# A change to a kernel

A Trainium2 kernel in raw Bass. Each change is traced through the code before it is run; then its result is given, and at the end why.

## The inputs

The reference program's inputs, by name, type and shape:

~~~text
L0_attn_a_hidden_states: float32 [2, 512, 256]
L0_attn_a_x_proj_w: float32 [48, 256]
L0_attn_a_dt_proj_w: float32 [256, 16]
L0_attn_a_dt_proj_b: float32 [256]
L0_attn_a_A_log: float32 [256, 16]
L0_attn_a_D: float32 [256]
L0_attn_b_gamma: float32 [256]
L0_attn_b_Wq: float32 [256, 2048]
L0_attn_b_Wkv: float32 [256, 256]
L0_attn_b_Wo: float32 [2048, 256]
L0_ffn_gate_w: float32 [16, 256]
L0_ffn_Wg: float32 [16, 256, 128]
L0_ffn_Wu: float32 [16, 256, 128]
L0_ffn_Wd: float32 [16, 128, 256]
L0_ffn_sWg: float32 [256, 256]
L0_ffn_sWu: float32 [256, 256]
L0_ffn_sWd: float32 [256, 256]
L1_attn_a_Wq: float32 [2048, 256]
L1_attn_a_Wk: float32 [512, 256]
L1_attn_a_Wv: float32 [512, 256]
L1_attn_a_Wo: float32 [256, 2048]
L1_attn_b_wq: float32 [256, 2048]
L1_attn_b_wk: float32 [256, 2048]
L1_attn_b_wv: float32 [256, 2048]
L1_attn_b_wo: float32 [2048, 256]
L1_ffn_gate_w: float32 [64, 256]
L1_ffn_w_gate: float32 [64, 256, 176]
L1_ffn_w_up: float32 [64, 256, 176]
L1_ffn_w_down: float32 [64, 176, 256]
L1_ffn_sw_gate: float32 [256, 352]
L1_ffn_sw_up: float32 [256, 352]
L1_ffn_sw_down: float32 [352, 256]
~~~

## The kernel

This version passes the check below. Parts that the changes do not touch are left out, as marked.

~~~python
import math
import concourse.bass as bass
from concourse import mybir
F32 = mybir.dt.float32
BF16 = mybir.dt.bfloat16
F32R = mybir.dt.float32r
ALU = mybir.AluOpType
ACT = mybir.ActivationFunctionType
AX = mybir.AxisListType
P = 128
T, H = 1024, 256
SEQ = 512
NSEQ = T // SEQ
NT, NC = T // P, H // P
# ... lines 15 to 21 left out
NE1, TOP1, FF1 = 64, 6, 176
# ... lines 23 to 25 left out
NG1 = NE1 // GE
# ... lines 27 to 30 left out
        self.sem = nc.alloc_semaphore(f"{name}_{nc.next_id()}") if sem is None else sem
        self.prime = prime
class Area:
    def __init__(self, nc, low, high):
        self.nc, self.low, self.high = nc, low, high
    def take(self, name, shape, dtype, top=False):
# ... lines 37 to 39 left out
        if top:
# ... lines 41 to 46 left out
class Stage:
# ... lines 48 to 72 left out
    def joined(self, eng):
        if self.nr:
            eng.sem_inc(self.g.left[(self.nr - 1) % 2].sem, 1)
    def retire(self, pool):
        pool.wait_ge(self.g.left[self.nr % 2].sem, 5 * (self.nr // 2 + 1))
# ... lines 78 to 84 left out
def wait(eng, count, n, i=0, per=0):
    if isinstance(i, int):
# ... lines 87 to 92 left out
class Norm:
    TOTALS = {"stats": NT, "moments": NT, "rooted": NSEQ, "over": NSEQ, "normed": NT, "turned": NT * NC,
              "kept_first": NC, "kept_second": NC, "high": NC * NSEQ, "low": NC * NSEQ}
    def __init__(self, st, g, turn, after=None, gamma=None, again=False, xt=True, xt_first=True):
        self.g, self.turn, self.after, self.gamma, self.again = g, turn, after, gamma, again
# ... lines 98 to 122 left out
        g, c, cut = self.g, self.c, slice(s * NT // 2, (s + 1) * NT // 2)
# ... lines 124 to 129 left out
    def normalise(self, dve, s):
        g, c, cut = self.g, self.c, slice(s * NT // 2, (s + 1) * NT // 2)
        wait(dve, c["rooted"], s + 1)
        dve.reciprocal(g.rstd[:, cut], g.std[:, cut]).then_inc(c["over"].sem, 1)
        wait(dve, c["over"], s + 1)
        wait(dve, c["moments"], (s + 1) * NT // 2)
        for t in self.tiles(s):
            dve.tensor_scalar(g.xn[:, t, :], g.x[:, t, :], g.mv[:, t, 0:1], g.rstd[:, t:t + 1],
                              ALU.subtract, ALU.mult).then_inc(c["normed"].sem, 1)
    def turns(self, pe, s):
        g = self.g
        for c in range(NC):
            for t in self.tiles(s):
                wait(pe, self.c["normed"], t + 1)
                at = t % (NT // 2) * P
                pe.transpose(self.turn(s, c)[:, at:at + P], g.xn[:, t, c * P:(c + 1) * P], g.ident[:, :]) \
                    .then_inc(self.c["turned"].sem, 1)
    def keep(self, eng, s, c, on_vector=False):
# ... lines 148 to 153 left out
        else:
            op = eng.tensor_copy(dst, src) if gamma is None else eng.tensor_scalar(dst, src, gamma, None, ALU.mult)
# ... lines 156 to 162 left out
    def low(self, dve, s, c):
        g, cut = self.g, slice(s * SEQ, (s + 1) * SEQ)
        wait(dve, self.c["high"], s * NC + c + 1)
        src, high, dst = self.turn(s, c), g.xh[:, c, cut].bitcast(F32), g.xl[:, c, cut]
        op = dve.tensor_tensor(dst, src, high, ALU.subtract) if self.gamma is None else \
            dve.scalar_tensor_tensor(dst, src, self.gamma[:, c:c + 1], high, ALU.mult, ALU.subtract)
        op.then_inc(self.c["low"].sem, 1)
    def parts_scalar(self, act, s):
        for kept in (True, False) if self.xt_first else (False, True):
            for c in range(NC):
                if not kept:
                    self.high(act, s, c)
                elif self.xt:
                    if not self.xt_first:
                        wait(act, self.c["low"], s * NC + c + 1)
                    self.keep(act, s, c)
    def parts_vector(self, dve, s):
        for c in range(NC):
            self.low(dve, s, c)
def selective_scan(st, g, d):
    c = st.c = {n: st.count(n) for n in (
        "loaded", "projected", "rows", "split", "dt", "own", "size", "relu", "nega", "minus", "e", "lg", "over",
        "ready", "spread_b", "spread_c", "copied", "decay", "driven", "state", "read", "summed", "gated", "turned",
        "selected", "paced", "left")}
# ... lines 187 to 214 left out
    norm = Norm(st, g, lambda s, k: wide[:, k, s * SEQ:(s + 1) * SEQ], after=lambda t: (g.arrived[t // (NT // 2)], 16))
    st.after = lambda t: (c["left"], t // 2 + 1)
    st.turned_first, st.wide_last = False, True
# ... lines 218 to 228 left out
    def _(pool):
        pool.wait_ge(c["loaded"].sem, 64)
        pool.tensor_copy(pick[:, :, :], pick1[:, :].unsqueeze(2).broadcast_to([A3, HALF, P])) \
            .then_inc(c["selected"].sem, 1)
        def read(i, u):
# ... lines 234 to 236 left out
            for s in range(NSEQ):
                wait(pool, c["state"], 2 * u + s + 1, i, 4)
                pool.tensor_tensor(term[:, k, seq(s)], state[:, k, seq(s)], cs[:, k, seq(s)], ALU.mult) \
# ... lines 240 to 246 left out
    def _(pe):
        norm.turns(pe, 0)
        norm.turns(pe, 1)
# ... lines 250 to 265 left out
        def spread(i, u, n):
            for which in range(2):
# ... lines 268 to 271 left out
                for s in range(NSEQ):
                    row = 2 * i + (n + which * N_STATE)
                    at = slice(row, row + 1) if isinstance(i, int) else bass.ds(row, 1)
# ... lines 275 to 310 left out
    def _(act):
# ... lines 312 to 320 left out
        act.activation(nega[:, :, :], alog, ACT.Exp).then_inc(c["nega"].sem, 1)
        for dc in range(NC):
# ... lines 323 to 328 left out
            act.activation(e[:, dc, :], size[:, dc, :], ACT.Exp, scale=-1.0).then_inc(c["e"].sem, 1)
# ... lines 330 to 332 left out
            act.activation(size[:, dc, :], lg[:, dc, :], ACT.Exp, scale=-1.0).then_inc(c["over"].sem, 1)
        act.wait_ge(c["minus"].sem, 1)
        def decays(i, dc, n):
            u = dc * N_STATE + n
            at = slice(n, n + 1) if isinstance(i, int) else bass.ds(2 * i + n, 1)
            for s in range(NSEQ):
                wait(act, c["state"], 2 * u - 1 + s, i, 4)
                act.sem_inc(c["paced"].sem, 1)
                act.activation(decay[:, seq(s)], delta[:, dc, seq(s)], ACT.Exp, scale=nega[:, dc, at]) \
# ... lines 342 to 353 left out
    def _(dve):
# ... lines 355 to 363 left out
        def link(op):
            n[0] += 1
            op.then_inc(c["own"].sem, 1)
            dve.wait_ge(c["own"].sem, n[0])
        dve.wait_ge(c["rows"].sem, 2)
        link(dve.tensor_copy(part[:, :], rows[0:A3, :]))
        dve.tensor_copy(stack[0:HALF, :], part[0:HALF, :])
        link(dve.tensor_tensor(rest[:, :], rows[0:A3, :], part[:, :], ALU.subtract))
        link(dve.tensor_copy(part[:, :], rest[:, :]))
        dve.tensor_copy(stack[HALF:2 * HALF, :], part[HALF:2 * HALF, :])
        link(dve.tensor_tensor(rest[:, :], rest[:, :], part[:, :], ALU.subtract))
        dve.tensor_copy(stack[2 * HALF:A3, :], rest[2 * HALF:A3, :]).then_inc(c["split"].sem, 1)
        dve.wait_ge(c["nega"].sem, 1)
        dve.tensor_scalar(nega[:, :, :], nega[:, :, :], -1.0, None, ALU.mult).then_inc(c["minus"].sem, 1)
        for dc in range(NC):
            dve.wait_ge(c["e"].sem, dc + 1)
            link(dve.tensor_scalar(lost[:, dc, :], e[:, dc, :], 1.0, 1.0, ALU.add, ALU.subtract))
            link(dve.tensor_tensor(lost[:, dc, :], e[:, dc, :], lost[:, dc, :], ALU.subtract))
            dve.wait_ge(c["over"].sem, dc + 1)
            link(dve.tensor_tensor(lost[:, dc, :], lost[:, dc, :], size[:, dc, :], ALU.mult))
            link(dve.tensor_tensor(lost[:, dc, :], lost[:, dc, :], lg[:, dc, :], ALU.add))
            link(dve.tensor_tensor(delta[:, dc, :], relu[:, dc, :], lost[:, dc, :], ALU.add))
            dve.tensor_tensor(du[:, dc, :], delta[:, dc, :], g.xt[:, dc, :], ALU.mult).then_inc(c["ready"].sem, 1)
        dve.wait_ge(c["ready"].sem, NC)
        def scan(i, dc, n):
# ... lines 389 to 391 left out
            dve.tensor_tensor(drive[:, k, :], du[:, dc, :], wide[:, 0, :], ALU.mult).then_inc(c["driven"].sem, 1)
            wait(dve, c["driven"], u + 1, i, 2)
            for s in range(NSEQ):
                wait(dve, c["read"], 2 * u - 3 + s, i, 4)
                wait(dve, c["decay"], 2 * u + s + 1, i, 4)
                dve.tensor_tensor_scan(state[:, k, seq(s)], decay[:, seq(s)], drive[:, k, seq(s)], 0.0,
                                       ALU.mult, ALU.add).then_inc(c["state"].sem, 1)
        def gate(dc):
            wait(dve, c["summed"], (dc + 1) * N_STATE)
            for s in range(NSEQ):
                dve.scalar_tensor_tensor(mixed[:, dc, seq(s)], g.xt[:, dc, seq(s)], dvec[:, dc:dc + 1],
                                         acc[:, seq(s)], ALU.mult, ALU.add).then_inc(c["gated"].sem, 1)
# ... lines 404 to 412 left out
        for t in range(0, NT, 2):
            dve.wait_ge(c["turned"].sem, NT + t + 2)
            x2 = g.x[:, t:t + 2, :].rearrange("p a h -> p (a h)")
            dve.tensor_tensor(x2, x2, wide[:, t // 4, (t % 4) * H:(t % 4 + 2) * H], ALU.add) \
                .then_inc(c["left"].sem, 1)
            if t == NT // 2 - 2:
                st.next.norm.stats(dve, 0)
def mixture(st, g, d, free, prior):
# ... lines 421 to 439 left out
    score = z4.take("score", [P, NT, NE0], F32, top=True)
    left = z4.take("left", [P, NT, NE0], F32, top=True)
    top = z4.take("top", [P, NT, 8], F32, top=True)
    total = z4.take("total", [P, NT], F32, top=True)
    weight = z4.take("weight", [P, NT, NU0], F32, top=True)
# ... lines 445 to 452 left out
    st.after = after
    st.nearly = (c["added"], 2 * (UNITS - 1))
    st.turned_first, st.wide_last = True, False
    norm = st.norm = Norm(st, g, lambda s, k: g.banks[:, (6 if s else 4) + k, :], after=prior.after)
# ... lines 457 to 465 left out
    def _(pe):
        def logits(s):
# ... lines 468 to 471 left out
            elif prior.wide_last:
                wait(pe, *prior.after(NT - 1))
# ... lines 474 to 502 left out
        if not prior.turned_first:
            norm.turns(pe, 0)
# ... lines 505 to 507 left out
        for u in range(UNITS):
            if u == TURN:
                wait(pe, c["added"], 2 * (TURN - 1))
                norm.turns(pe, 1)
            if u == TURN + 1:
                logits(1)
            if u == NU0 + TURN:
                wait(pe, c["added"], 2 * (u - 1))
                st.next.norm.turns(pe, 0)
            if u == 0:
                wait(pe, *prior.after(NT - 1))
# ... lines 519 to 534 left out
    def _(act):
        def split(n):
            wait(act, full[n % 4], 16 * (n // 4 + 1))
            if n == 2:
                wait(act, *prior.after(NT - 1))
                st.joined(act)
            act.activation(w_high(n), raw[:, n % 4, :], ACT.Copy).then_inc(c["w_high"].sem, 1)
        def gates(s):
            act.wait_ge(c["logits"].sem, s + 1)
            act.activation(score[:, s * HALF:(s + 1) * HALF, :].rearrange("p t e -> p (t e)"),
                           g.banks[:, 6 - 2 * s, 0:HALF * NE0], ACT.Sigmoid).then_inc(c["gates"].sem, 1)
        if not prior.turned_first:
            norm.root(act, 0)
        split(0)
        if not prior.turned_first:
            norm.parts_scalar(act, 0)
        split(1)
        if prior.turned_first:
            act.preload_act_table(ACT.Sqrt)
        norm.root(act, 1)
        act.preload_act_table(ACT.Sigmoid)
        gates(0)
        act.preload_act_table(ACT.Silu)
        for u in range(UNITS):
# ... lines 559 to 562 left out
            act.activation(silu[:, u % 2, :], g.banks[:, 2 * (u % 2), :], ACT.Silu).then_inc(c["silu"].sem, 1)
# ... lines 564 to 566 left out
            if u == TURN:
                norm.parts_scalar(act, 1)
            if u == TURN + 1:
                gates(1)
                act.preload_act_table(ACT.Silu)
            if u == NU0 + 1:
                st.next.norm.root(act, 0)
                act.preload_act_table(ACT.Silu)
            if u == NU0 + TURN:
                st.next.norm.parts_scalar(act, 0)
    @st.gpsimd
    def _(pool):
        st.joined(pool)
        for n in range(NU0):
            wait(pool, c["w_high"], n + 1)
            pool.tensor_tensor(w_low(n), raw[:, n % 4, :], w_high(n).bitcast(F32), ALU.subtract) \
                .then_inc(c["w_low"].sem, 1)
    @st.vector
    def _(dve):
        own = [0]
        def link(op):
            own[0] += 1
            op.then_inc(c["own"].sem, 1)
            dve.wait_ge(c["own"].sem, own[0])
        def route(s):
            cut = slice(s * HALF, (s + 1) * HALF)
            dve.wait_ge(c["gates"].sem, s + 1)
            for t in norm.tiles(s):
                op = dve.max(top[:, t, :], score[:, t, :])
            link(op)
            for t in norm.tiles(s):
                op = dve.match_replace(left[:, t, :], top[:, t, :], score[:, t, :], -1.0)
            link(op)
            link(dve.scalar_tensor_tensor(left[:, cut, :], left[:, cut, :], 0.0, score[:, cut, :], ALU.is_lt, ALU.mult))
            link(dve.reduce_sum(total[:, cut], left[:, cut, :], axis=AX.X))
            link(dve.tensor_scalar(total[:, cut], total[:, cut], 1e-6, None, ALU.add))
            link(dve.reciprocal(total[:, cut], total[:, cut]))
            link(dve.tensor_scalar(total[:, cut], total[:, cut], ROUTED_SCALE, None, ALU.mult))
            link(dve.tensor_tensor(weight[:, cut, 0:NE0], left[:, cut, :],
                                   total[:, cut].unsqueeze(2).broadcast_to([P, HALF, NE0]), ALU.mult))
        def product(u):
            wait(dve, c["silu"], u + 1)
            wait(dve, c["low"], u - 1)
            dve.tensor_tensor(inner[:, u % 2, :], silu[:, u % 2, :], g.banks[:, 2 * (u % 2) + 1, :], ALU.mult) \
                .then_inc(c["prod"].sem, 1)
        def inner_low(u):
            wait(dve, c["high"], u + 1)
            dve.tensor_tensor(inner_lo[:, u % 2, :], inner[:, u % 2, :], inner_hi[:, u % 2, :].bitcast(F32),
                              ALU.subtract).then_inc(c["low"].sem, 1)
        def add(u):
            s, n = u // NU0, u % NU0
            wait(dve, c["down"], u + 1)
            for t in range(HALF):
# ... lines 620 to 622 left out
                last = dve.scalar_tensor_tensor(x, outs(u)[:, t, :], weight[:, s * HALF + t, n:n + 1], x,
                                                ALU.mult, ALU.add)
                if t % 2 == 1:
                    last.then_inc(c["added"].sem, 1)
        if not prior.turned_first:
            norm.normalise(dve, 0)
        norm.stats(dve, 1)
        if not prior.turned_first:
            norm.parts_vector(dve, 0)
# ... lines 632 to 637 left out
        for u in range(1, UNITS):
# ... lines 639 to 641 left out
            if u == TURN:
                norm.parts_vector(dve, 1)
# ... lines 644 to 649 left out
            if u == NU0 + TURN:
                st.next.norm.parts_vector(dve, 0)
        add(UNITS - 1)
def attention(st, g, d, prior, name, kv_every, window, gamma=None, again=False):
# ... lines 654 to 658 left out
    NQ = SEQ // P
# ... lines 660 to 682 left out
    c = st.c = {n: st.count(n, p) for n, p in (
        ("loaded", 0), ("wo_even", 0), ("wo_odd", 0), ("wo_high", 0), ("wo_low", 2), ("o_high", 0), ("o_low", 0),
        ("o_used", 0), ("wq_even", 0), ("wq_odd", 0), ("kv_even", 0), ("kv_odd", 0), ("ready", 0), ("turns", 0),
# ... lines 686 to 688 left out
        ("vproj", 4), ("vkept", 4), ("scores", 8), ("peak", 0), ("expd", 8), ("recip", 0), ("normed", 0), ("normed_v", 0),
        ("turned", 8), ("pt_v", 8), ("pt_a", 8), ("values", 6), ("okept", 4), ("left", 0))}
# ... lines 691 to 703 left out
    wk_lo = (z3 if PAIRED else z4).take("wk_lo", [P, KVSLOTS, NC, P], F32R, top=PAIRED)
# ... lines 705 to 710 left out
    if PAIRED:
        wv_hi = z3.take("wv_hi", [P, NC, 2 * P], F32R, top=PAIRED)
        wv_lo = z3.take("wv_lo", [P, NC, 2 * P], F32R, top=PAIRED)
    prob = z3.take("prob", [P, NSEQ, WIDTH], F32)
    pt = z3.take("pt", [P, NSEQ, NQ, PTW], F32)
    peak = z4.take("peak", [P, NSEQ, NQ], F32)
    sums = z4.take("sums", [P, NSEQ, NQ], F32)
# ... lines 718 to 721 left out
    norm = st.norm = Norm(st, g, lambda s, k: banks[:, (0 if s else 6) + k, :], after=prior.after, gamma=gamma, again=again,
                          xt=not PAIRED, xt_first=False)
    st.after = lambda t: (c["left"], t // 2 + 1)
    st.turned_first, st.wide_last = True, False
# ... lines 726 to 728 left out
    def cosed_at(i, m, r):
        if isinstance(i, int) and i * BODY + m == 0:
# ... lines 731 to 742 left out
    def value_steps(i, n):
        if not PAIRED:
            return []
        if n % 4 == 3 and (not isinstance(i, int) or i * BODY + n + 1 < UNITS):
# ... lines 747 to 749 left out
    def _(sp):
        def load(i, h):
            at = bass.ds(i * U + h, 1) if not isinstance(i, int) else slice(i * U + h, i * U + h + 1)
# ... lines 753 to 781 left out
    def _(pe):
# ... lines 783 to 828 left out
        def score(i, m, gi):
# ... lines 830 to 833 left out
            wait(pe, c["expd"], NG * (m - 1) + gi + 1, i, NG * BODY)
# ... lines 835 to 863 left out
        def sum_values(i, n):
# ... lines 865 to 873 left out
            if not VBANK:
                m = min(n + 2, UNITS - i * BODY) if isinstance(i, int) else n + 2
# ... lines 876 to 884 left out
            last.then_inc(c["values"].sem, 1)
        def out_half(u):
            t, half = u // 2, u % 2
            wait(pe, c["wo_low"], HEADS)
            wait(pe, c["o_low"], u + 1)
            to = banks[:, t // 2, (t % 2) * H:(t % 2 + 1) * H]
            for h in range(WO):
                o_hi, o_lo = high_head(u, h), o_low_half(u)[:, h, :]
                hi, lo = (w[:, half * WO + h, :] for w in (wo_hi, wo_lo))
                pe.matmul(to, o_hi, hi, start=(half == h == 0), stop=False)
                pe.matmul(to, o_hi, lo, start=False, stop=False)
                last = pe.matmul(to, o_lo, hi, start=False, stop=(half == 1 and h == WO - 1))
            last.then_inc(c["o_used"].sem, 1)
        def slot(i, n):
            static = isinstance(i, int)
# ... lines 900 to 906 stand in the diff
            if static and i == LOOPS and n == BODY - 1:
                wait(pe, c["expd"], NG * UNITS)
                out_half(0)
            for gi in range(NG):
                if live(n + 1):
                    score(i, n + 1, gi)
                if live(n):
                    turn(i, n, gi)
            for q in value_steps(i, n)[:1]:
                value_step(i, q)
            if live(n + 3):
                rope_unit(i, n + 3, 0)
                if kv(n + 3):
                    rope_unit(i, n + 3, 1)
            if live(n):
                sum_values(i, n)
            if static and i == LOOPS and n == BODY - 1:
                out_half(1)
            for q in value_steps(i, n)[1:]:
                value_step(i, q)
            if not PAIRED and live(n + 2) and kv(n + 2) and not (static and i == 0 and n == -2):
                value_unit(i, n + 2)
        if not prior.turned_first:
            norm.turns(pe, 0)
        norm.wait_parts(pe, 0)
        wait(pe, *prior.nearly)
# ... lines 933 to 938 stand in the diff
        for n in range(-2, 0):
            slot(0, n)
        with pe.Fori(0, LOOPS) as i:
            for n in range(BODY):
                slot(i, n)
        for n in range(BODY):
            slot(LOOPS, n)
        for u in range(2, 2 * NT):
            if u == 13:
                st.next.norm.turns(pe, 0)
            out_half(u)
    def o_half(u):
        return o[:, (u % 2) * WO:(u % 2 + 1) * WO, u // 2 * P:(u // 2 + 1) * P]
    def o_low_half(u):
        return o_low[:, (u % 2) * WO:(u % 2 + 1) * WO, u // 2 * P:(u // 2 + 1) * P]
# ... lines 954 to 965 left out
    def head_at(i, h):
        return bass.ds(i * U + h, 1) if not isinstance(i, int) else slice(i * U + h, i * U + h + 1)
# ... lines 968 to 988 left out
    def _(act):
        for n in ("swapped", "part_high", "expd", "pt_a", "okept", "vkept", "wq_high", "wk_high", "wv_high"):
# ... lines 991 to 1005 left out
        def swap_halves(i, m, which):
            r = before(m, "rope") + which
            wait(act, c["proj"], r + 1, i, per_rope)
            wait(act, c["rotated"], r - 1, i, per_rope)
            act.activation(swap[0:P // 2, r % 2, :], p_bank[r % 2][P // 2:P, :], ACT.Copy)
            act.activation(swap[P // 2:P, r % 2, :], p_bank[r % 2][0:P // 2, :], ACT.Copy) \
                .then_inc(c["swapped"].sem, 1)
# ... lines 1013 to 1029 left out
        def exps(i, m, gi):
            s = m % NSEQ
            wait(act, c["peak"], NG * m + gi + 1, i, NG * BODY)
            wait(act, c["turned"], NG * (m - 2) + gi + 1, i, NG * BODY)
            for t in groups[gi]:
                n = len(keys[t]) * P
                last = act.activation(prob[:, s, cols[t]:cols[t] + n], s_bank[gi][:, psum_col[t]:psum_col[t] + n],
                                      ACT.Exp, bias=peak[:, s, t:t + 1], accum_out=sums[:, s, t:t + 1])
            last.then_inc(c["expd"].sem, 1)
        def slot(i, n):
            static = isinstance(i, int)
# ... lines 1041 to 1057 left out
            if live(n + 3):
                swap_halves(i, n + 3, 0)
                if kv(n + 3):
                    swap_halves(i, n + 3, 1)
# ... lines 1062 to 1074 left out
                act.activation(v[:, m % NSEQ].rearrange("p t n -> p (t n)"), v_bank, ACT.Copy) \
                    .then_inc(c["vkept"].sem, 1)
        def o_high(u):
            wait(act, c["proj"], before(BODY, "rope") + LOOPS * per_rope)
            wait(act, c["okept"], UNITS // 2 + 1 if u == 0 else UNITS - 1 if u < NT else UNITS)
            wait(act, c["o_used"], u - 1)
            act.activation(high_half(u), o_half(u).rearrange("p (a h) n -> p a h n", a=2), ACT.Copy) \
                .then_inc(c["o_high"].sem, 1)
        if not prior.turned_first:
            norm.root(act, 0)
        st.joined(act)
        weights_high(0, 0)
        if not prior.turned_first:
            norm.parts_scalar(act, 0)
        if prior.turned_first:
# ... lines 1090 to 1102 stand in the diff
            for n in range(BODY):
                slot(i, n)
        for n in range(BODY):
            slot(LOOPS, n)
            if n in (BODY - 3, BODY - 2):
                o_high(n - (BODY - 3))
        for u in range(2, 2 * NT):
            o_high(u)
            if u == 11:
                st.next.norm.root(act, 0)
            if u == 14:
                st.next.norm.parts_scalar(act, 0)
    @st.vector
    def _(dve):
        if not prior.turned_first:
            norm.normalise(dve, 0)
        norm.stats(dve, 1)
        if not prior.turned_first:
            norm.parts_vector(dve, 0)
        st.joined(dve)
        dve.wait_ge(c["loaded"].sem, 48)
        dve.tensor_scalar(mask[:, :, :], mask1[:, :, :], NEG, None, ALU.mult) \
# ... lines 1125 to 1127 left out
        def peaks(i, m, gi):
            s = m % NSEQ
            wait(dve, c["scores"], NG * m + gi + 1, i, NG * BODY)
            wait(dve, c["expd"], NG * (m - 2) + gi + 1, i, NG * BODY)
            for t in groups[gi]:
                last = dve.reduce_max(peak[:, s, t:t + 1],
                                      s_bank[gi][:, psum_col[t]:psum_col[t] + len(keys[t]) * P],
                                      axis=AX.X, negate=True)
            last.then_inc(c["peak"].sem, 1)
        def recips(i, m, gi):
            s = m % NSEQ
            wait(dve, c["expd"], NG * m + gi + 1, i, NG * BODY)
            cut = slice(groups[gi][0], groups[gi][-1] + 1)
            dve.reciprocal(recip[:, s, cut], sums[:, s, cut]).then_inc(c["recip"].sem, 1)
        def rope_low(i, m, which):
# ... lines 1143 to 1146 left out
            dve.tensor_tensor(lo[:, s, :], cosed_at(i, m, r), hi[:, s, :].bitcast(F32), ALU.subtract) \
                .then_inc(c["part_low"].sem, 1)
        def rotate(i, m, which):
# ... lines 1150 to 1152 left out
            dve.tensor_tensor(cosed_at(i, m, r), p_bank[r % 2], ropes[:, which, 0, :], ALU.mult) \
                .then_inc(c["cosed"].sem, 1)
            dve.tensor_tensor(swap[:, r % 2, :], swap[:, r % 2, :], ropes[:, which, 1, :], ALU.mult) \
                .then_inc(c["sined"].sem, 1)
        def slot(i, n):
            static = isinstance(i, int)
# ... lines 1159 to 1167 left out
            if live(n + 1):
# ... lines 1169 to 1171 left out
                for t in groups[-1]:
                    row = prob[:, s, cols[t]:cols[t] + len(keys[t]) * P]
                    last = dve.tensor_scalar(row, row, recip[:, s, t:t + 1], None, ALU.mult)
# ... lines 1175 to 1180 left out
                rotate(i, n + 3, 0)
                if kv(n + 3):
                    rotate(i, n + 3, 1)
            if n % NSEQ == 0 and live(n + 4):
                out_low(i, n + 4)
        def out_low(i, m):
            h = m // NSEQ
            wait(dve, c["wo_high"], h + 1, i, U)
            dve.tensor_tensor(wo_lo[:, head_at(i, h), :], wo[:, h % 2:h % 2 + 1, :],
                              wo_hi[:, head_at(i, h), :].bitcast(F32), ALU.subtract).then_inc(c["wo_low"].sem, 1)
        def o_low(u):
            wait(dve, c["o_high"], u + 1)
            half = o_half(u).rearrange("p (a h) n -> p a h n", a=2)
            to = o_low_half(u).rearrange("p (a h) n -> p a h n", a=2)
            dve.tensor_tensor(to, half, high_half(u).bitcast(F32), ALU.subtract).then_inc(c["o_low"].sem, 1)
# ... lines 1196 to 1203 stand in the diff
            for n in range(BODY):
                slot(i, n)
        for n in range(BODY):
            slot(LOOPS, n)
            if n in (BODY - 3, BODY - 2):
                o_low(n - (BODY - 3))
        def add_out(pair):
            dve.wait_ge(c["o_used"].sem, 4 * (pair + 1))
            x2 = g.x[:, 2 * pair:2 * pair + 2, :].rearrange("p a h -> p (a h)")
            dve.tensor_tensor(x2, x2, banks[:, pair, :], ALU.add).then_inc(c["left"].sem, 1)
        for u in range(2, 2 * NT):
            o_low(u)
            if u >= 5 and u % 4 == 1:
                add_out(u // 4 - 1)
            if u == 9:
# ... lines 1219 to 1221 left out
            if u == 15:
                st.next.norm.parts_vector(dve, 0)
        add_out(NT // 2 - 1)
    @st.gpsimd
    def _(pool):
        for n in ("rotated", "wq_low", "wk_low", "wv_low"):
            pool.sem_inc(c[n].sem, c[n].prime)
        def weights_low(i, m):
            h = m // NSEQ
            wait(pool, c["wq_high"], h + 1, i, U)
            pool.tensor_tensor(wq_lo[:, h % 2], wq[:, h % 2], wq_hi[:, h % 2].bitcast(F32), ALU.subtract) \
                .then_inc(c["wq_low"].sem, 1)
            if has_kv(m) and (kv_every < HEADS or m == 0):
# ... lines 1235 to 1237 left out
                pool.tensor_tensor(wk_lo[:, k], wkv[:, k, 0], wk_hi[:, k].bitcast(F32), ALU.subtract) \
                    .then_inc(c["wk_low"].sem, 1)
        def norms(i, m, gi):
            s = m % NSEQ
            wait(pool, c["recip"], NG * m + gi + 1, i, NG * BODY)
            pool.sem_inc(c["turns"].sem, 1)
            for t in groups[gi]:
                part = prob[:, s, cols[t]:cols[t] + len(keys[t]) * P]
                last = pool.tensor_scalar(part, part, recip[:, s, t:t + 1], None, ALU.mult)
            last.then_inc(c["normed"].sem, 1)
        def value_weights_low(i, h):
# ... lines 1249 to 1251 left out
            pool.tensor_tensor(wv_lo[:, :, cut], wkv[:, k, 1], wv_hi[:, :, cut].bitcast(F32), ALU.subtract) \
# ... lines 1253 to 1259 left out
        def slot(i, n):
            static = isinstance(i, int)
# ... lines 1262 to 1268 left out
            if PAIRED and n % 4 in (1, 2) and live(n + 4 - n % 4):
                value_weights_low(i, (n + 4) // 2 if n % 4 == 2 else (n + 3) // 2)
            if live(n + 3):
                rotated(i, n + 3, 0)
                if kv(n + 3):
                    rotated(i, n + 3, 1)
        st.joined(pool)
        weights_low(0, 0)
        for n in range(-3, 0):
            slot(0, n)
        with pool.Fori(0, LOOPS) as i:
            for n in range(BODY):
                slot(i, n)
        for n in range(BODY):
            slot(LOOPS, n)
def capacity_mixture(st, g, d, prior, free, opened, out=None):
    c = st.c = {n: st.count(n, p) for n, p in (
        ("loaded", 0), ("own_v", 0), ("logits", 0), ("shared_w", 0), ("peak", 0), ("expd", 0), ("masked", 0),
        ("places", 0), ("sparts", 0), ("routed", 0), ("sinner", 0), ("ssilu", 0), ("sprod", 0), ("shigh", 0), ("slow", 0),
        ("sw_high", 0), ("sw_low", 0), ("xpart", 0), ("xrest", 0),
        ("gu_first", 0), ("gu_second", 0), ("gu_third", 0), ("gu_fourth", 0),
        ("d_first", 0), ("d_second", 0), ("d_third", 0), ("d_fourth", 0),
        ("picked", 4), ("paired", 4), ("gathered", 4), ("weighed", 4), ("buffered", 4), ("sloted", 4), ("spread0", 4), ("spread1", 4),
        ("kept0", 4), ("kept1", 4), ("inner", 4), ("silu", 4), ("acted", 4), ("turned", 4), ("moved", 4),
        ("down", 4), ("split", 4), ("summed", 4), ("chain", 0), ("parted", 0), ("added", 0), ("stored", 0))}
    gu_full, d_full = ([c[f"{w}_{n}"] for n in ("first", "second", "third", "fourth")] for w in ("gu", "d"))
    SENTINEL, FLOOR = 3e38, -3e38
    HT = NT // NSEQ
    BODY = 4
    HALF = BODY // 2
    LOOPS = NG1 // BODY - 1
    z1, z2, z3, z4 = st.areas()
    wgu, wd = [], []
    for area in (z3, z3, z1, z1):
        wgu.append(area.take("wgu", [P, GE, NC, 2 * FF1], F32))
        wd.append(area.take("wd", [HF1, GE, 2, H], F32))
    router = z3.take("router", [P, NC, NE1], F32)
    ranks1 = z3.take("ranks", [P, 2 * P], F32)
    ranks = z3.take("ranks_b", [P, 2 * P], BF16)
    slot1 = z3.take("slot1", [P, CAP], F32)
    own = z3.take("own", [P, GE * 3], F32)
    peak = z3.take("peak", [P, NT], F32)
    sums = z3.take("sums", [P, NT], F32)
    wtmp = z3.take("wtmp", [P, 2, GE * 3], F32)
    wslot = z3.take("wslot", [P, 2], F32)
    top = z3.take("top", [P, NT, 8], F32)
    maskb = z3.take("maskb", [P, NT, NE1], BF16)
    ahead = z3.take("ahead", [P, NT, NE1], BF16)
    score = z1.take("score", [P, NT, NE1 + 2], F32)
    left = z1.take("left", [P, NT, NE1 + 2], F32)
    place = z1.take("place", [P, NT, NE1], F32)
    wrest = z1.take("wrest", [P, NT, NE1], F32)
    wpart = z1.take("wpart", [P, NT, NE1], BF16)
    wparts = z1.take("wparts", [P, NT, NE1, 3], BF16)
# ... lines 1323 to 1350 left out
    norm = st.norm = Norm(st, g, lambda s, k: banks[:, (2 if s else 0) + k, :], after=prior.after)
    st.after = lambda t: (c["added"], t // 2 + 1)
    st.nearly = (c["added"], 1)
    st.turned_first, st.wide_last = False, False
    wparts_g = wparts[:, :, :, :].rearrange("p t (n e) c -> p t n (e c)", e=GE)
    b_sh = g.banks[:, 0:4, :]
    @st.sync
    def _(sp):
# ... lines 1359 to 1364 left out
        def load(i, k):
            at = bass.ds(BODY * i + k, 1) if not isinstance(i, int) else slice(BODY * i + k, BODY * i + k + 1)
# ... lines 1367 to 1369 left out
            if isinstance(i, int):
# ... lines 1371 to 1386 left out
    def live(i, m):
        return not isinstance(i, int) or 0 <= i * BODY + m < NG1
    @st.tensor
    def _(pe):
        for n in ("inner", "down", "gathered", "weighed", "spread0", "spread1", "turned", "summed"):
            pe.sem_inc(c[n].sem, c[n].prime)
        def logits(s):
            norm.wait_xt(pe, s)
            for t in norm.tiles(s):
                for kc in range(NC):
                    last = pe.matmul(banks[:, s, t % HT * NE1:(t % HT + 1) * NE1], g.xt[:, kc, t * P:(t + 1) * P],
                                     router[:, kc, :], start=(kc == 0), stop=(kc == NC - 1))
            last.then_inc(c["logits"].sem, 1)
        def count_places():
            pe.wait_ge(c["masked"].sem, 1)
            for t in range(NT):
                pe.matmul(banks[:, 2, t * NE1:(t + 1) * NE1], ranks[:, 0:P], maskb[:, t, :], start=True, stop=False)
                last = pe.matmul(banks[:, 2, t * NE1:(t + 1) * NE1], ranks[:, P:], ahead[:, t, :],
# ... lines 1405 to 1421 left out
        pe.wait_ge(c["sw_low"].sem, 1)
        shared(0)
        wait(pe, *prior.after(NT - 1))
        st.joined(pe)
        norm.turns(pe, 1)
# ... lines 1427 to 1435 left out
        pe.wait_ge(c["sw_low"].sem, 2)
# ... lines 1437 to 1443 left out
                pe.matmul(acc[:, t, :], shin_hi[:, j, cut], shd_lo[:, j, :], start=False, stop=True,
                          skip_group_check=True)
                pe.matmul(acc[:, t, :], shin_lo[:, j, cut], shd_hi[:, j, :], start=False, stop=True,
                          skip_group_check=True)
        pe.wait_ge(c["parted"].sem, 1)
        def gather(i, q):
            wait(pe, c["paired"], 2 * q + 2, i, BODY)
            wait(pe, c["buffered"], q, i, HALF)
            for hc in range(NC):
                for t in range(NT):
                    for part in (x_hi, x_lo):
                        last = pe.matmul(b_gather[:, hc * 2 * P:(hc + 1) * 2 * P], part[:, t, hc * P:(hc + 1) * P],
                                         pair[:, t, :], start=(t == 0 and part is x_hi),
                                         stop=(t == NT - 1 and part is x_lo))
            last.then_inc(c["gathered"].sem, 1)
        def weigh(i, m):
            k = m % 2
            wait(pe, c["sloted"], m, i, BODY)
            at = bass.ds(BODY * i + m, 1) if not isinstance(i, int) else slice(BODY * i + m, BODY * i + m + 1)
            for t in range(NT):
                last = pe.matmul(b_weight, pick[:, k, t, :], wparts_g[:, t, at, :].rearrange("p o w -> p (o w)"),
                                 start=(t == 0), stop=(t == NT - 1))
            last.then_inc(c["weighed"].sem, 1)
        def spread(i, m, half):
            k = m % 2
            if half == 0:
                wait(pe, c["picked"], m + 1, i, BODY)
            wait(pe, c["kept1" if half == 0 else "kept0"], m + half, i, BODY)
            for j in range(4):
                t = 4 * half + j
                last = pe.matmul(b_spread[:, j * P:(j + 1) * P], pick[:, k, t, :], g.identb[:, :],
                                 start=True, stop=True)
            last.then_inc(c[f"spread{half}"].sem, 1)
        def inner(i, n):
            k = n % 2
            wait(pe, gu_full[n % BODY], 16 * (n // BODY) + 16, i, 16)
# ... lines 1480 to 1503 left out
        def sum_up(i, n):
# ... lines 1505 to 1508 left out
            for t in range(NT):
# ... lines 1510 to 1512 left out
                if isinstance(i, int) and i == LOOPS and n == BODY - 1 and t == NT // 2 - 1:
# ... lines 1514 to 1540 left out
    def _(act):
        for n in ("buffered", "silu", "moved", "kept1"):
            act.sem_inc(c[n].sem, c[n].prime)
        def shared_silu(n):
            act.wait_ge(c["sinner"].sem, n + 1)
            wait(act, c["sprod"], n - 1)
            act.activation(shsilu[:, n % 2, :], b_sh[:, (n % 2) * 2, :], ACT.Silu).then_inc(c["ssilu"].sem, 1)
        def shared_high(n):
            s, j = n // NSH, n % NSH
            act.wait_ge(c["sprod"].sem, n + 1)
            act.activation(shin_hi[:, j, s * SEQ:(s + 1) * SEQ], shinner[:, n % 2, :], ACT.Copy) \
                .then_inc(c["shigh"].sem, 1)
        st.joined(act)
        norm.root(act, 1)
        shared_silu(0)
        norm.parts_scalar(act, 1)
# ... lines 1557 to 1570 stand in the diff
                wait(act, c["acted"], n, i, BODY)
                act.activation(silu[:, :], b_inner[:, 0:FF1], ACT.Silu).then_inc(c["silu"].sem, 1)
            if n % 2 == 1 and live(i, n + 1):
                q = (n + 1) // 2
                wait(act, c["gathered"], q + 1, i, HALF)
                wait(act, c["inner"], n + 1, i, BODY)
                act.activation(buf[:, :, :].rearrange("p c s -> p (c s)"), b_gather, ACT.Copy) \
                    .then_inc(c["buffered"].sem, 1)
            if live(i, n):
                wait(act, c["turned"], n + 1, i, BODY)
                wait(act, c["down"], n, i, BODY)
                act.activation(actt[:, :, :].rearrange("p c s -> p (c s)"), b_turn, ACT.Copy) \
                    .then_inc(c["moved"].sem, 1)
                m = n + BODY - 1
                if live(i, m) and (not isinstance(i, int) or i * BODY + m >= BODY):
                    at = bass.ds(BODY * i + m, 1) if not isinstance(i, int) else slice(BODY * i + m, BODY * i + m + 1)
# ... lines 1587 to 1601 left out
        if st.next:
            act.preload_act_table(ACT.Sqrt)
    @st.gpsimd
    def _(pool):
        st.joined(pool)
        pool.wait_ge(c["shared_w"].sem, 32)
        for n, (w, hi, lo) in enumerate(((shgu, shgu_hi, shgu_lo), (shd, shd_hi, shd_lo))):
            w, hi, lo = (a[tuple([slice(None)] * len(a.shape))] for a in (w, hi, lo))
            pool.tensor_copy(hi, w).then_inc(c["sw_high"].sem, 1)
            pool.wait_ge(c["sw_high"].sem, n + 1)
            pool.tensor_tensor(lo, w, hi.bitcast(F32), ALU.subtract).then_inc(c["sw_low"].sem, 1)
        for n in range(NSH * NSEQ):
# ... lines 1614 to 1616 left out
            pool.tensor_tensor(shin_lo[:, j, cut], shinner[:, n % 2, :], shin_hi[:, j, cut].bitcast(F32),
                               ALU.subtract).then_inc(c["slow"].sem, 1)
    @st.vector
    def _(dve):
# ... lines 1621 to 1623 left out
        def link(op):
            done[0] += 1
            op.then_inc(c["own_v"].sem, 1)
            dve.wait_ge(c["own_v"].sem, done[0])
        norm.stats(dve, 1)
        st.joined(dve)
        def shared_product(n):
            dve.wait_ge(c["ssilu"].sem, n + 1)
            wait(dve, c["slow"], n - 1)
            dve.tensor_tensor(shinner[:, n % 2, :], shsilu[:, n % 2, :],
                              b_sh[:, (n % 2) * 2 + 1, :], ALU.mult).then_inc(c["sprod"].sem, 1)
        dve.memset(score[:, :, NE1:], SENTINEL)
        dve.memset(ahead[:, 0, :], 0.0)
        dve.wait_ge(c["loaded"].sem, 64)
        dve.tensor_copy(ranks[:, :], ranks1[:, :])
        def choose(s):
            cut, bank = slice(s * HT, (s + 1) * HT), banks[:, s, 0:HT * NE1].rearrange("p (t e) -> p t e", e=NE1)
            dve.wait_ge(c["logits"].sem, s + 1)
            link(dve.tensor_copy(score[:, cut, 0:NE1], bank))
# ... lines 1643 to 1652 stand in the diff
            link(op)
            link(dve.tensor_scalar(maskb[:, cut, :], left[:, cut, 0:NE1], FLOOR / 2, None, ALU.is_lt))
        def count_ahead(first, beyond):
            for t in range(first, beyond):
                op = dve.tensor_tensor(ahead[:, t, :], ahead[:, t - 1, :], maskb[:, t - 1, :], ALU.add)
                if t < NT - 1:
                    link(op)
            if beyond == NT:
                op.then_inc(c["masked"].sem, 1)
        norm.normalise(dve, 1)
        norm.wait_xn(dve)
        shared_product(0)
        choose(0)
        norm.parts_vector(dve, 1)
        count_ahead(1, HT + 1)
# ... lines 1668 to 1688 stand in the diff
            link(dve.tensor_tensor(wrest[:, :, :], wrest[:, :, :], wpart[:, :, :], ALU.subtract))
            link(dve.tensor_copy(wpart[:, :, :], wrest[:, :, :]))
            dve.tensor_copy(wparts[:, :, :, 1], wpart[:, :, :])
            link(dve.tensor_tensor(wrest[:, :, :], wrest[:, :, :], wpart[:, :, :], ALU.subtract))
            link(dve.tensor_copy(wparts[:, :, :, 2], wrest[:, :, :]))
        def rest_of_tokens():
            dve.wait_ge(c["xpart"].sem, 1)
            dve.tensor_tensor(x_lo[:, :, :], g.xn[:, :, :], x_hi[:, :, :].bitcast(F32), ALU.subtract) \
                .then_inc(c["xrest"].sem, 1)
            dve.wait_ge(c["xrest"].sem, 1)
            dve.sem_inc(c["parted"].sem, 1)
        def picks(i, m):
            wait(dve, c["spread1"], m - 1, i, BODY)
            at = bass.ds((BODY * i + m) * GE, GE) if not isinstance(i, int) \
                else slice((BODY * i + m) * GE, (BODY * i + m + 1) * GE)
            dve.tensor_tensor(pick[:, m % 2].rearrange("p t (e s) -> p t e s", s=CAP),
                              place[:, :, at].unsqueeze(3).broadcast_to([P, NT, GE, CAP]),
                              slot1[:, :].unsqueeze(1).unsqueeze(1).broadcast_to([P, NT, GE, CAP]),
                              ALU.is_equal).then_inc(c["picked"].sem, 1)
        def pairs(i, q, half):
            if half == 0:
                wait(dve, c["gathered"], q, i, HALF)
            at = bass.ds((BODY * i + 2 * q) * GE, 2 * GE) if not isinstance(i, int) \
                else slice((BODY * i + 2 * q) * GE, (BODY * i + 2 * q + 2) * GE)
            cut = slice(half * NT // 2, (half + 1) * NT // 2)
            dve.tensor_tensor(pair[:, cut, :].rearrange("p t (e s) -> p t e s", s=CAP),
                              place[:, cut, at].unsqueeze(3).broadcast_to([P, NT // 2, 2 * GE, CAP]),
                              slot1[:, :].unsqueeze(1).unsqueeze(1)
                              .broadcast_to([P, NT // 2, 2 * GE, CAP]), ALU.is_equal).then_inc(c["paired"].sem, 1)
        def slot(i, n):
            if n % 2 == 0 and live(i, n + 2):
                pairs(i, (n + 2) // 2, 0)
            if live(i, n):
                wait(dve, c["silu"], n + 1, i, BODY)
                wait(dve, c["turned"], n, i, BODY)
                dve.tensor_tensor(acted[:, :], silu[:, :], b_inner[:, FF1:2 * FF1], ALU.mult) \
                    .then_inc(c["acted"].sem, 1)
            if live(i, n + 1):
# ... lines 1727 to 1732 left out
                dve.tensor_tensor_reduce(out=wtmp[:, m % 2, :], in0=b_weight, in1=own[:, :], scale=1.0, scalar=0.0,
                                         op0=ALU.mult, op1=ALU.add, accum_out=wslot[:, m % 2:m % 2 + 1]) \
                    .then_inc(c["sloted"].sem, 1)
            if live(i, n + 2):
                picks(i, n + 2)
            if live(i, n):
                k = n % 2
                wait(dve, c["down"], n + 1, i, BODY)
                wait(dve, c["sloted"], n + 1, i, BODY)
                wait(dve, c["summed"], n - 1, i, BODY)
                dve.tensor_scalar(y[:, :], b_out, wslot[:, k:k + 1], None, ALU.mult).then_inc(c["chain"].sem, 1)
                dve.tensor_scalar(yparts[:, k, 0, :], b_out, wslot[:, k:k + 1], None, ALU.mult) \
                    .then_inc(c["chain"].sem, 1)
                wait(dve, c["chain"], 2 * n + 2, i, 2 * BODY)
                dve.tensor_tensor(yparts[:, k, 1, :], y[:, :], yparts[:, k, 0, :].bitcast(F32), ALU.subtract) \
# ... lines 1748 to 1758 stand in the diff
        with dve.Fori(1, LOOPS) as i:
            for n in range(BODY):
                slot(i, n)
        for n in range(BODY):
            slot(LOOPS, n)
        for t in range(0, NT, 2):
            wait(dve, c["summed"], NG1 + t // (NT // 2))
            x2 = g.x[:, t:t + 2, :].rearrange("p a h -> p (a h)")
            dve.tensor_tensor(x2, x2, acc[:, t:t + 2, :].rearrange("p a h -> p (a h)"), ALU.add) \
                .then_inc(c["added"].sem, 1)
            if t == NT // 2 - 2 and st.next:
                st.next.norm.stats(dve, 0)
class Shared:
    pass
def hybrid_layers_kernel(nc, ins, out):
# ... lines 1774 to 1796 left out
    g.norm = {n: nc.alloc_semaphore(f"norm_{n}_{nc.next_id()}") for n in Norm.TOTALS}
    g.keeping = 0
    g.cleared, g.left = Count(nc, "cleared"), [Count(nc, "left_even"), Count(nc, "left_odd")]
    with nc.psum_tensor("banks", [P, 8, SEQ], F32) as g.banks, nc.Block() as block:
# ... lines 1801 to 1803 left out
        mixture(mix_a, g, ins, free=(scan.c["ready"], NC), prior=scan)
# ... lines 1805 to 1807 left out
        mixture(mix_b, g, ins, free=(mqa.c["okept"], HEADS * NSEQ), prior=mqa)
# ... lines 1809 to 1883 left out
def kernel(**inputs):
# ... lines 1885 to 1928 left out
    weights = {
# ... lines 1930 to 1933 left out
    for n, (wq, wk, wv, wo) in weights.items():
# ... lines 1935 to 1960 left out
~~~

## The check

Each version is built for the chip and then run in the instruction-level simulator with its race detector on. The run must end, and the outputs must be finite and agree with the reference within bounds. A version can fail by a data race, a semaphore race, a deadlock, NaN or inf, wrong values, a read of memory that it has not written, or a refusal by the build. The simulator fills memory that was never written with NaN and refuses most reads of bytes that still belong to an earlier tile. The race detector takes semaphore waits and drains, with what follows from them, as order. Queue order serves between TensorE's matmuls and transposes, except in the row-tile case below; on another engine it does not order a compute instruction's write after an earlier compute instruction's read, whatever the distance. It also counts as data races, when nothing orders them, two engines on one PSUM bank and 32-partition quadrant, reads included; two matmuls from different row tiles of one tiling mode into one bank and quadrant; and two Pool instructions in which different Q7 cores both read or both write the same 16 partitions, the cores being counted from each operand's start partition. A wait on an engine's compute instruction covers its earlier compute instructions. Most reads of SBUF or PSUM bytes last written under another tensor's name are refused, padding included.

## Change 1, to the kernel above

~~~diff
--- before.py
+++ after.py
@@ -900,7 +900,8 @@
             live = lambda m: not static or 0 <= i * BODY + m < UNITS
             kv = lambda m: has_kv(m) and (kv_every < HEADS or static and i * BODY + m < NSEQ)
             if static and i == 0 and n == -2:
-                norm.turns(pe, 1)
+                if prior.turned_first:
+                    norm.turns(pe, 1)
                 norm.wait_parts(pe, 1)
             if static and i == 0 and n == -1:
                 pe.wait_ge(c["ready"].sem, 1)
@@ -933,6 +934,8 @@
         rope_unit(0, 0, 0)
         wait(pe, *prior.after(NT - 1))
         st.joined(pe)
+        if not prior.turned_first:
+            norm.turns(pe, 1)
         rope_unit(0, 0, 1)
         if not PAIRED:
             value_unit(0, 0)
@@ -1090,13 +1093,17 @@
             act.preload_act_table(ACT.Sqrt)
             swap_halves(0, 0, 0)
             norm.root(act, 1)
+            act.preload_act_table(ACT.Exp)
+            swap_halves(0, 0, 1)
+            norm.parts_scalar(act, 1)
         else:
             norm.root(act, 1)
+            act.preload_act_table(ACT.Exp)
             swap_halves(0, 0, 0)
-        swap_halves(0, 0, 1)
+            norm.parts_scalar(act, 1)
+            swap_halves(0, 0, 1)
         if PAIRED:
             value_weights_high(0, 0)
-        norm.parts_scalar(act, 1)
         for n in range(-2, 0):
             slot(0, n)
         with act.Fori(0, LOOPS) as i:
@@ -1196,8 +1203,8 @@
         norm.normalise(dve, 1)
         out_low(0, 0)
         rotate(0, 0, 0)
+        norm.parts_vector(dve, 1)
         rotate(0, 0, 1)
-        norm.parts_vector(dve, 1)
         for n in range(-2, 0):
             slot(0, n)
         with dve.Fori(0, LOOPS) as i:
@@ -1557,14 +1564,13 @@
         shared_high(0)
         for n in range(1, NSH * NSEQ):
             shared_silu(n)
-            if n == 4:
+            shared_high(n)
+            if n == 3:
                 norm.wait_xn(act)
                 act.activation(x_hi[:, :, :], g.xn[:, :, :], ACT.Copy).then_inc(c["xpart"].sem, 1)
-            shared_high(n)
-            if n == 2:
-                act.wait_ge(c["peak"].sem, 1)
-                act.activation(wrest[:, :, :], wrest[:, :, :], ACT.Exp).then_inc(c["expd"].sem, 1)
-                act.preload_act_table(ACT.Silu)
+        act.wait_ge(c["peak"].sem, 1)
+        act.activation(wrest[:, :, :], wrest[:, :, :], ACT.Exp).then_inc(c["expd"].sem, 1)
+        act.preload_act_table(ACT.Silu)
         def slot(i, n):
             if live(i, n):
                 wait(act, c["inner"], n + 1, i, BODY)
@@ -1643,10 +1649,8 @@
             for t in norm.tiles(s):
                 op = dve.max(top[:, t, :], score[:, t, 0:NE1])
             link(op)
-            op = dve.tensor_tensor(wrest[:, cut, :], score[:, cut, 0:NE1],
-                                   top[:, cut, 0:1].broadcast_to([P, HT, NE1]), ALU.subtract)
             if s == 1:
-                op.then_inc(c["peak"].sem, 1)
+                shared_product(2)
             link(dve.memset(top[:, cut, TOP1:], SENTINEL))
             for t in norm.tiles(s):
                 op = dve.match_replace(left[:, t, :], top[:, t, :], score[:, t, :], FLOOR)
@@ -1668,21 +1672,22 @@
         shared_product(1)
         choose(1)
         count_ahead(HT + 1, NT)
-        shared_product(2)
+        dve.tensor_tensor(wrest[:, :, :], score[:, :, 0:NE1], top[:, :, 0:1].broadcast_to([P, NT, NE1]),
+                          ALU.subtract).then_inc(c["peak"].sem, 1)
         shared_product(3)
         dve.wait_ge(c["places"].sem, 1)
         link(dve.tensor_scalar(place[:, :, :].rearrange("p t e -> p (t e)"), banks[:, 2, :], 1.0, 2.0 * CAP,
                                ALU.add, ALU.min))
         link(dve.tensor_tensor(place[:, :, :], place[:, :, :], maskb[:, :, :], ALU.mult))
-        dve.wait_ge(c["expd"].sem, 1)
-        link(dve.reduce_sum(sums[:, :], wrest[:, :, :], axis=AX.X))
-        link(dve.reciprocal(sums[:, :], sums[:, :]))
         shared_product(4)
-        link(dve.scalar_tensor_tensor(wrest[:, :, :], left[:, :, 0:NE1], FLOOR / 2, wrest[:, :, :],
-                                      ALU.is_lt, ALU.mult))
-        link(dve.tensor_tensor(wrest[:, :, :], wrest[:, :, :],
-                               sums[:, :].unsqueeze(2).broadcast_to([P, NT, NE1]), ALU.mult))
-        shared_product(5)
+        def weights():
+            dve.wait_ge(c["expd"].sem, 1)
+            link(dve.reduce_sum(sums[:, :], wrest[:, :, :], axis=AX.X))
+            link(dve.reciprocal(sums[:, :], sums[:, :]))
+            link(dve.scalar_tensor_tensor(wrest[:, :, :], left[:, :, 0:NE1], FLOOR / 2, wrest[:, :, :],
+                                          ALU.is_lt, ALU.mult))
+            link(dve.tensor_tensor(wrest[:, :, :], wrest[:, :, :],
+                                   sums[:, :].unsqueeze(2).broadcast_to([P, NT, NE1]), ALU.mult))
         def split_weights():
             link(dve.tensor_copy(wpart[:, :, :], wrest[:, :, :]))
             dve.tensor_copy(wparts[:, :, :, 0], wpart[:, :, :])
@@ -1748,11 +1753,13 @@
                     .then_inc(c["split"].sem, 1)
             if n % 2 == 0 and live(i, n + 2):
                 pairs(i, (n + 2) // 2, 1)
+        picks(0, 0)
+        shared_product(5)
         pairs(0, 0, 0)
         pairs(0, 0, 1)
-        picks(0, 0)
+        rest_of_tokens()
+        weights()
         split_weights()
-        rest_of_tokens()
         slot(0, -1)
         for n in range(BODY):
             slot(0, n)
~~~

### Trace

1. The diff, hunk by hunk.
 - Attention PE, slot(0,-2): `norm.turns(pe, 1)` stays only where `prior.turned_first`.
 - Attention PE preamble: otherwise turns(1) runs after `st.joined(pe)`, before `rope_unit(0, 0, 1)`. It writes banks 0 and 1.
 - Attention ACT: an Exp preload is added. `parts_scalar(act, 1)` moves ahead of `value_weights_high(0, 0)`, and in the else branch ahead of `swap_halves(0, 0, 1)`.
 - Attention DVE: `parts_vector(dve, 1)` moves ahead of `rotate(0, 0, 1)`.
 - Capacity ACT: the x_hi copy moves from n == 4 to n == 3, after shared_high. The Exp of wrest moves behind the loop.
 - Capacity choose: the per-half wrest subtraction is removed, and `shared_product(2)` enters choose(1).
 - Capacity DVE: one full wrest subtraction increments peak. The normalisation of wrest becomes `weights()`.
 - Capacity DVE preamble: the new order is picks, shared_product(5), two pairs, rest_of_tokens, weights, split_weights.

2. Attention, prior not turned first. Does the earlier turns(1) deadlock? PE waits for normed 5 to 8, which `norm.normalise(dve, 1)` raises after rooted 2. ACT's root(act, 1) precedes both swaps and needs no rope result. ACT's first swap waits for proj 1, from `rope_unit(0, 0, 0)`, already issued. parts_scalar(1) takes the high parts from turned, then waits for low where xt holds. DVE reaches low after rotate(0,0,0), which needs only the first swap. Then ACT makes its second swap, `swap_halves(0, 0, 1)`, and DVE rotates its result. No cycle appears in the printed lines.

3. Do banks 0 and 1 still hold the prior stage's data when turns(1) writes them? `wait(pe, *prior.after(NT - 1))` stands before it and requires all four final adds. In the passing order rope_unit(0,0,1) preceded turns(1) with no printed wait for its readers; the p_bank definition is left out, so separation of those banks cannot be read directly. No fault is shown there.

4. Attention, prior turned first. ACT's swap 1 waits for proj 2. PE issues rope_unit(0,0,1) before slot(0,-2) and its turns(1). High follows on ACT, then low on DVE, then rotate(0,0,1), whose swap is already done. Where PAIRED holds, moving value_weights_high later delays Pool's `value_weights_low`, which precedes rotated(0,0,0) in Pool's slot -3. ACT's swap 1 needs only `wait(act, c["rotated"], r - 1, ...)` with r = 1, a count of 0. The turns and parts of half 1 do not use rotated in any printed line. This closes.

5. Capacity wrest. The single subtraction reads `top[:, :, 0:1]`. The memset alters only columns TOP1 = 6 onward, and the last max of each half was linked, its wait covering the earlier ones. Peak rises once, to 1. ACT waits peak 1, runs Exp in place and raises expd; `weights()` waits expd 1 before reading. All [P, 8, 64] shapes agree. left and sums are linked where read.

6. Capacity ACT and DVE counts. Product 2 in choose(1) needs ssilu 3. ACT reaches silu(2) after shared_high(1), which needs sprod 2; shared_product(1) precedes choose(1). silu(2) also needs sinner 3. If PE issued count_places before shared(2), masked could never arrive, because it is raised after choose(1). That PE order is among lines 1405 to 1435, left out, so it proves neither outcome.

7. The later products: high(3) needs sprod 4, from product 3; the x_hi copy needs wait_xn only. high(5) needs sprod 6, from product 5, which follows `picks(0, 0)`. picks needs no ACT result for m = 0. DVE waits xpart after product 5; ACT gave it at n == 3. DVE then waits expd, and ACT can leave its loop because product 5 was issued. No ACT/DVE cycle exists.

8. picks(0,0) and pairs(0,0,*) read place, finished by `link(dve.tensor_tensor(place...))`, and slot1, loaded behind `dve.wait_ge(c["loaded"].sem, 64)`. PE learns of them by picked and paired. These close.

9. Who orders wparts against its PE reader? The writes are in split_weights, to `wparts[:, :, :, 0]`, `1` and `2`. The reader is weigh, `wparts_g[:, t, at, :]`. Its printed waits are only `wait(pe, c["sloted"], m, i, BODY)`; for m = 0 the count is 0, so nothing written by DVE is required. wparts has no semaphore of its own: the split_weights lines raise only own_v, through link, and no printed PE line waits for own_v.

10. What protected it before? DVE ran split_weights(), then rest_of_tokens(), whose last act is `dve.sem_inc(c["parted"].sem, 1)`. The last linked write, `link(dve.tensor_copy(wparts[:, :, :, 2], wrest[:, :, :]))`, had completed by then, its wait covering DVE's earlier instructions. PE's `pe.wait_ge(c["parted"].sem, 1)` therefore covered wparts. After the change rest_of_tokens() comes first, so parted reaches 1 while weights() and split_weights() have not been issued.

11. Can another wait cover it? gather(0,0) waits paired 2, raised by pairs(0,0,1), before rest_of_tokens. spread(0,0,0) waits picked 1, raised by picks(0,0), earlier still, and kept1 at count 0. spread(0,0,1) waits kept0 at count 1. Its raiser is in lines left out; if DVE raises it in slot(0,-1), it comes after split_weights and would cover any weigh placed behind spread half 1. The PE slot's order of weigh and spread is also left out. weigh itself carries no such wait, and a weigh placed after spread half 0 but ahead of half 1 reads wparts unordered.

12. Could DVE's sloted or later signals help? The reduction in slot(0,-1) reads b_weight, the output of weigh(0,0), so sloted for m = 0 follows weigh and cannot precede it. picks(0,1), which raises picked to 2, follows that reduction. Of DVE's signals after split_weights, only kept0 could reach PE before weigh(0,0). The Trainium skill's overview says engines run in parallel and synchronise only through semaphores, so elapsed time during gather gives no order.

13. Does the early parted break the PSUM side? It still follows shared_product(5), which reads b_sh, and the place read of banks 2. x_lo is covered by xrest before parted. Those parts remain ordered.

14. Forecast. The attention moves and the ACT loop close on printed waits; a PE-order deadlock around shared(2) is possible but unshown. The leading finding is wparts: its sole printed protection, parted, now fires before its writes, and weigh(0,0) has no wait of its own. The likely first failure is a data race between DVE's writes of wparts and PE's weigh(0,0). The kept0 wait, if it stands before weigh, is what would let the version pass.

Verdict before the run: it fails with a data race (chance of passing: 40 in 100).

### Result

The version failed with a data race.

~~~text
RaceCondition: Single-core race (core 0)
READ(wparts_530_531) without proper synchronization with prior op WRITE(wparts_530_531) which is DVE instruction #1848, but this READ is only synchronized with DVE instructions through #1842.
Prior Instruction I-15681 : DVE TensorCopy wait:S[own_v_432]>=23 out=[dt.bfloat16@wparts_530_531_set:[[1536, 128], [3, 512]]] in=[dt.bfloat16@wpart_528_529_set:[[512, 128], [1, 512]]] 
Current Instruction I-6471 :  PE Matmult out=[dt.float32@banks_set+3424:[[4096, 128], [1, 12]]] in=[dt.bfloat16@wparts_530_531_set:[[1536, 128], [1, 12]], dt.bfloat16@pick_534_535_set:[[2048, 128], [1, 128]]] start_tensor_calc=True stop_tensor_calc=False tile_size=(128, 128) tile_position=(0, 0) 
~~~

## Trying a fix

Steps 9 to 11 found this: DVE #1848, I-15681, is a TensorCopy into wparts_530_531 behind own_v 23; PE's Matmult I-6471, reading wparts and pick, is synchronised with DVE only through #1842. weigh needs a count raised after split_weights(), while parted 1 can still release gather.

~~~diff
--- before.py
+++ after.py
@@ -1466,4 +1466,6 @@
         def weigh(i, m):
             k = m % 2
+            if isinstance(i, int) and i == 0 and m == 0:
+                pe.wait_ge(c["parted"].sem, 2)
             wait(pe, c["sloted"], m, i, BODY)
             at = bass.ds(BODY * i + m, 1) if not isinstance(i, int) else slice(BODY * i + m, BODY * i + m + 1)
@@ -1761,4 +1763,5 @@
         weights()
         split_weights()
+        dve.sem_inc(c["parted"].sem, 1)
         slot(0, -1)
         for n in range(BODY):
~~~

The last write of wparts is linked, so parted 2 follows all three columns, and weigh(0, 0) waits for it. The second increment follows the first on DVE, so the wait for 1 stays safe. weights() needs expd, which likely needs no PE work behind weigh, so no deadlock is expected. The risks are a left-out use of parted's total and another race hidden so far, perhaps over shared space. Chance of passing: 80 in 100.

The patched version passed the check.

The run confirms that `parted` 2 orders the first `weigh` behind the `wparts` writes and that the check finds no other fault; the patched version was not run on a chip. It cures the fault: the second increment directly follows the linked last copy, and the wait that stands ahead of `gather` is still for the first. Whether the PE slot calls `gather` before the first `weigh` is in lines left out. The printed code shows no other reader to mend, and no line of the change is taken back.

## Why change 1 failed

An increment orders only what its engine has finished or waited for before it. `weigh` itself waits only for `sloted`, at count 0 in its first call, so before the change only the order of `split_weights()` before `rest_of_tokens()` let `parted` cover `wparts`. A chip is exposed too (not run): the Trainium skill's architecture page says engines synchronise only through semaphores and calls unsynchronised access to the same memory a real hazard.

The trace in hindsight. The trace's forecast was right. Steps 9 and 10 decided it. Steps 11 and 12 left `kept0` open because its raiser and the PE slot order are left out; the message settles that for this read, since the last DVE instruction that PE was synchronised with comes before `split_weights()`. Step 6's possible deadlock around `shared(2)` also rested on left-out lines; the patched version, which does not touch that order, ran to its end, so it does not arise. Step 3 left the separation of banks 0 and 1 unread; the patched version raised no complaint there. The trace did not single out which copy, column 0, the checker would name.

To carry over. When a block of writes on one engine is moved behind the increment that another engine waits for, list every buffer which that increment covered, and check that each reader is still ordered after the writes, by a wait of its own, by an earlier wait on its engine, or by a chain through other engines.
